# A change to a kernel

A Trainium2 kernel in raw Bass. Each change is traced through the code before it is run; then its result is given, and at the end why.

## The inputs

From the reference program:

~~~python
kernel_name = 'mk_seq_preln_d1_jaxref_r8_11cc29'
~~~

The reference program's inputs, by name, type and shape:

~~~text
L0_attn_x: float32 [4, 256, 512]
L0_attn_in_proj_w: float32 [18560, 512]
L0_attn_conv_w: float32 [10240, 1, 4]
L0_attn_conv_b: float32 [10240]
L0_attn_dt_bias: float32 [128]
L0_attn_A_log: float32 [128]
L0_attn_D: float32 [128]
L0_attn_norm_w: float32 [8192]
L0_attn_out_proj_w: float32 [512, 8192]
L0_ffn_w1: float32 [1792, 512]
L0_ffn_w1_scale: float32 [14, 4]
L0_ffn_w3: float32 [1792, 512]
L0_ffn_w3_scale: float32 [14, 4]
L0_ffn_w2: float32 [512, 1792]
L0_ffn_w2_scale: float32 [4, 14]
~~~

## The kernel

This version passes the check below. Parts that the changes do not touch are left out, as marked.

~~~python
from contextlib import ExitStack
import concourse.bass as bass
from concourse import mybir
F32 = mybir.dt.float32
F32R = mybir.dt.float32r
BF16 = mybir.dt.bfloat16
ALU = mybir.AluOpType
ACT = mybir.ActivationFunctionType
AX = mybir.AxisListType.X
P = 128
B, S, HID = 4, 256, 512
H, HD, N, G, K = 128, 64, 128, 8, 4
INTER = H * HD
TOK = B * S
HALF = TOK // 2
TT = TOK // P
KD = HID // P
TILES = INTER // P
TPG = TILES // G
PAR = K + 3
FF = 1792
FC = 256
NFC = FF // FC
QB = 128
FP8_MAX = 448.0
EPS = 1e-5
UNITS = 6
SLOT = [0, 1, 2, 3, 0, 1]
class Tally:
    def __init__(self, sem, start, step, window=0):
        self.sem, self.start, self.step, self.win = sem, start, step, window
    def at(self, g, j, n):
        return g * (TPG * self.step + self.win) + j * self.step + (self.start + n)
    def window(self, g, n):
        return g * (TPG * self.step + self.win) + (TPG * self.step + self.start + n)
def over_tiles(eng, step, window):
    with eng.Fori(0, G - 1) as g:
        with eng.Fori(0, TPG // 2) as p:
# ... lines 39 to 41 left out
    with eng.Fori(0, TPG // 2 - 1) as p:
        step(G - 1, 2 * p, 0, True, True)
        step(G - 1, 2 * p + 1, 1, True, True)
    step(G - 1, TPG - 2, 0, True, False)
    step(G - 1, TPG - 1, 1, False, False)
    window(G - 1, False)
def over_chunks(eng, chunk):
    with eng.Fori(0, NFC // 2) as p:
        chunk(2 * p, 0, True)
        chunk(2 * p + 1, 1, True)
# ... lines 52 to 58 stand in the diff
        def sem(name):
            return ctx.enter_context(nc.semaphore(name))
        xhi = sb("xhi", [P, KD, TOK], F32R)
        xlo = sb("xlo", [P, KD, TOK], F32R)
        gated = sb("gated", [P, TPG, TOK])
        resid = sb("resid", [P, TT, HID])
        wo_hi = sb("wo_hi", [P, TPG, HID], F32R)
        wo_lo = sb("wo_lo", [P, TPG, HID], F32R)
        wo_raw = sb("wo_raw", [P, HID])
        w_raw = sb("w_raw", [P, 2, HID])
        w_hi = sb("w_hi", [P, 2, 2, HID], F32R)
        w_lo = sb("w_lo", [P, 2, 2, HID], F32R)
        g_hi = sb("g_hi", [P, 2, 4, P], F32R)
        g_lo = sb("g_lo", [P, 2, 4, P], F32R)
        v = sb("v", [P, 2, HALF])
        hs = sb("hs", [P, 2, TOK])
        gate = sb("gate", [P, 2, TOK])
        xdt = sb("xdt", [P, TT, P])
# ... lines 77 to 95 stand in the diff
        minus_half = sb("minus_half", [P, TT])
        rg = sb("rg", [P, TT])
        qs = sb("qs", [P, 2, 4])
        qr = sb("qr", [P, 2, 4])
        flat = gated[:, :, :].rearrange("p a f -> p (a f)")
        xn = flat[:, 0:2 * HID].rearrange("p (a f) -> p a f", a=2)
        pre = [flat[:, i * TOK:(i + 1) * TOK] for i in range(TPG)]
# ... lines 103 to 106 left out
        rev, revrem = dte[:, 0:HALF], dte[:, HALF:TOK]
        r_part = flat[:, 4 * TOK:6 * TOK].bitcast(BF16)[:, 0:3 * TOK].rearrange("p (k f) -> p k f", k=3)
        neg_part = flat[:, 6 * TOK:8 * TOK].bitcast(BF16)[:, 0:3 * TOK].rearrange("p (k f) -> p k f", k=3)
        rev_part = pre[0].bitcast(BF16)[:, 0:3 * HALF].rearrange("p (k f) -> p k f", k=3)
        f_raw = [M[:, 0:2, :].rearrange("p a f -> p (a f)"), M[:, 2:4, :].rearrange("p a f -> p (a f)"),
                 cb[:, 0:2, :].rearrange("p a f -> p (a f)")]
        fh = flat[:, 3 * TOK:4 * TOK].rearrange("p (a f) -> p a f", a=4)
# ... lines 114 to 122 left out
        def bank(name):
            return ctx.enter_context(nc.psum_tensor(name, [P, HALF], F32))
        proj = [bank("proj0"), bank("proj1")]
        diff = [bank("diff0"), bank("diff1")]
        ybank = [bank("y0"), bank("y1")]
        trb = bank("trb")
        misc = bank("misc")
        xbank = proj + diff
        bc_banks = ((diff, proj), (proj, diff))
        s_x = [sem(f"x{t}_loaded") for t in range(TT)]
        s_par = sem("params_loaded")
        s_wdt = sem("wdt_loaded")
        s_ffs = sem("ffn_scales_loaded")
        s_const = sem("consts_made")
        s_wdt_split = sem("wdt_split")
# ... lines 138 to 146 left out
        s_dtv = sem("dt_biased")
# ... lines 148 to 152 left out
        s_expa = sem("exp_a_log")
# ... lines 154 to 159 left out
        s_rows = sem("rows_stored")
        s_raw = [sem("w_raw0_loaded"), sem("w_raw1_loaded")]
        s_rowq = [sem("rows_even_loaded"), sem("rows_odd_loaded")]
        s_out = sem("out_stored")
        split = Tally(sem("w_split"), 6, 2, 2)
        upper = Tally(sem("w_upper"), 6, 2, 2)
        ready = Tally(sem("proj_ready"), 8, 4, 4)
        taken = Tally(sem("proj_taken"), 8, 4, 4)
        tap = Tally(sem("tap_done"), 6, 2, 4)
        convs = Tally(sem("conv_inner"), 12, 4, 8)
        tanh = Tally(sem("tanh_done"), 8, 4, 4)
        silu = Tally(sem("silu_done"), 6, 2, 4)
# ... lines 172 to 180 stand in the diff
        sqs = Tally(sem("squares_done"), 0, 2)
        sacc = Tally(sem("squares_added"), 2, 2)
        woraw = Tally(sem("wo_raw_loaded"), 0, 16)
        woscaled = Tally(sem("wo_scaled"), 0, 1)
        wohi = Tally(sem("wo_upper"), 0, 1)
        wolo = Tally(sem("wo_lower"), 1, 1)
        varr = Tally(sem("var_ready"), 0, 0, 1)
        rdone = Tally(sem("rms_done"), 0, 0, 2)
        rroot = Tally(sem("rms_root"), 0, 0, 1)
        zeroed = Tally(sem("squares_zeroed"), 1, 0, 1)
        ghi = Tally(sem("g_upper"), 1, 0, 16)
        glo = Tally(sem("g_lower"), 2, 0, 16)
        gused = Tally(sem("g_used"), 2, 0, 16)
        oadded = Tally(sem("out_added"), 2, 0, TT)
        cbr = Tally(sem("cb_ready"), 1, 0, 1)
        cbd = Tally(sem("cb_done"), 3, 0, 3)
# ... lines 197 to 211 left out
        def halves(t, h):
            return t[:, h * HALF:(h + 1) * HALF]
        def per_batch(ap):
            return ap.rearrange("p (b s) -> p b s", b=2)
        @block.sync
        def _(sp):
            for t in range(TT):
# ... lines 219 to 226 stand in the diff
                for i in range(2):
                    if before is not None:
                        sp.wait_ge(split.sem, before + (i - 1))
                    sp.dma_start(w_raw[:, i, :], win[n, i, :, :]).then_inc(s_raw[i], 16)
# ... lines 231 to 249 stand in the diff
                sp.dma_start(wo_raw[:, :], wout[TPG * g + j, :, :]).then_inc(woraw.sem, 16)
                if nxt:
                    sp.wait_ge(dready.sem, dready.at(g, j, 1))
                    load_rows(TPG * g + j + 1, 1 - par_)
                if nxt2:
                    load_pair(9 * g + j + 3, split.at(g, j, 0))
            def window(g, nxt):
                if nxt:
                    load_pair(9 * g + 11, split.window(g, 0))
            over_tiles(sp, step, window)
            sp.wait_ge(yready.sem, yready.window(G - 1, 0))
            sp.wait_ge(mdone.sem, mdone.window(G - 1, 0))
            def load_ffn(c, first):
                for w, src in enumerate((w1, w3, w2)):
                    if not first:
                        sp.wait_ge(f_hid, 3 * c + w - 2)
                        sp.wait_ge(f_lod, 3 * c + w - 2)
                    sp.dma_start(f_raw[w], src[c, :, :]).then_inc(f_ld[w], 16)
            sp.dma_start(s1_sb[:, :, :, :], s1.partition_broadcast(P)).then_inc(s_ffs, 16)
            sp.dma_start(s3_sb[:, :, :, :], s3.partition_broadcast(P)).then_inc(s_ffs, 16)
            sp.dma_start(s2_sb[:, :, :, :], s2.partition_broadcast(P)).then_inc(s_ffs, 16)
            load_ffn(0, True)
            with sp.Fori(1, NFC) as c:
                load_ffn(c, False)
            for t in range(TT):
                sp.wait_ge(f_acc, TT * (NFC - 1) + t + 3)
                sp.dma_start(out[t * P:(t + 1) * P, :], resid[:, t, :]).then_inc(s_out, 16)
            sp.wait_ge(s_out, 16 * TT)
        @block.gpsimd
        def _(pool):
            e = nc.gpsimd
            pool.sem_inc(gdone.sem, 2)
            pool.sem_inc(sacc.sem, 2)
            pool.sem_inc(glo.sem, 2)
# ... lines 284 to 297 stand in the diff
                cols = slice(first, first + count)
# ... lines 299 to 306 stand in the diff
            e.tensor_tensor(wo_lo[:, 0, :], wdt_raw, wo_hi[:, 0, :].bitcast(F32), ALU.subtract)\
                .then_inc(s_wdt_split, 1)
            def split_piece(slot, i, parts):
                pool.wait_ge(upper.sem, parts + (i + 1))
# ... lines 311 to 317 left out
            wholes = ((acum, rem, r_part), (rev, revrem, rev_part))
# ... lines 319 to 326 left out
            def step(g, j, par_, nxt, nxt2):
# ... lines 328 to 330 left out
                e.tensor_tensor(wo_lo[:, bass.ds(j, 1), :].rearrange("p a f -> p (a f)"), wo_raw[:, :],
                                wo_hi[:, bass.ds(j, 1), :].rearrange("p a f -> p (a f)").bitcast(F32),
# ... lines 333 to 335 left out
                for h in range(2):
                    pool.wait_ge(ysum.sem, ysum.at(g, j, h + 1))
                    pool.wait_ge(taken.sem, taken.at(g, j, 0))
                    e.tensor_tensor(gated[:, bass.ds(j, 1), h * HALF:(h + 1) * HALF],
                                    hs[:, par_:par_ + 1, h * HALF:(h + 1) * HALF],
                                    gate[:, par_:par_ + 1, h * HALF:(h + 1) * HALF], ALU.mult)\
                        .then_inc(gdone.sem, 1)
                for h in range(2 if nxt else 0):
                    pool.wait_ge(gdone.sem, gdone.at(g, j, h + 1))
                    pool.wait_ge(sacc.sem, sacc.at(g, j, h - 1))
                    pool.sem_inc(s_held_p)
                    one = gated[:, bass.ds(j, 1), h * HALF:(h + 1) * HALF]
                    e.tensor_tensor(sq[:, h:h + 1, :], one, one, ALU.mult).then_inc(sqs.sem, 1)
                pool.wait_ge(zeroed.sem, zeroed.at(g, 0, 0))
                for h in range(2):
                    pool.wait_ge(sqs.sem, sqs.at(g, j, h + 1))
                    pool.wait_ge(sacc.sem, sacc.at(g, j, h - 1))
                    e.tensor_tensor(halves(sqacc, h), halves(sqacc, h), sq[:, h, :], ALU.add)\
                        .then_inc(sacc.sem, 1)
            def window(g, nxt):
                def lower(i):
                    t, kk = i // 2, i % 2
                    pool.wait_ge(ghi.sem, ghi.window(g, i + 1))
                    if i == 0:
                        pool.wait_ge(gdone.sem, gdone.window(g, 0))
                    pool.wait_ge(gused.sem, gused.window(g, i - 1))
                    e.tensor_tensor(g_lo[:, kk, :, :], gated[:, 4 * kk:4 * kk + 4, t * P:(t + 1) * P],
                                    g_hi[:, kk, :, :].bitcast(F32), ALU.subtract).then_inc(glo.sem, 1)
                for i in range(16):
                    lower(i)
                    if i == 3:
                        pool.wait_ge(rdone.sem, rdone.window(g, 1))
                        e.tensor_tensor(rg[:, :], rg[:, :], minus_half[:, :], ALU.pow).then_inc(rroot.sem, 1)
                    if i in (8, 10) and nxt:
                        split_piece(1, i // 10, split.window(g, 0))
                    if not nxt:
                        if i == 5:
                            pool.wait_ge(s_ffs, 48)
                        if i in (5, 9):
                            dequantise(0, i // 8)
                        if i in (7, 11):
                            ffn_lower(0, 0, i // 8)
                        if i >= 4 and i % 2 == 0:
                            roots(n2, i // 2 - 1, i // 2 - 2, 1)
                if not nxt:
                    for t in range(TT - 2, TT):
                        roots(n2, t + 1, t, 1)
            def dequantise(c, w):
                sc = (s1_sb, s3_sb, s2_sb)[w]
                pool.wait_ge(f_ld[w], 16 * c + 16)
                if w < 2:
                    raw = f_raw[w].rearrange("p (k n f) -> p n k f", k=KD, n=2)
                    scale = sc[:, bass.ds(c, 1), :, :].rearrange("p a n k -> p (a n) k")
                else:
                    raw = f_raw[w].rearrange("p (k n f) -> p k n f", k=2, n=4)
                    scale = sc[:, bass.ds(c, 1), :, :].rearrange("p a k n -> p (a k) n")
                shape = list(raw.shape)
                e.tensor_tensor(raw, raw, scale.unsqueeze(3).broadcast_to(shape), ALU.mult).then_inc(f_deq, 1)
# ... lines 394 to 401 left out
                for w in range(2 if nxt else 0):
                    dequantise(c + 1, w)
                    ffn_lower(c + 1, 1 - par_, w)
            over_chunks(pool, chunk)
# ... lines 406 to 412 stand in the diff
                e.copy(xhi[:, :, t * P:(t + 1) * P],
                       xbank[t % 4][:, :].rearrange("p (k f) -> p k f", k=KD)).then_inc(n["upper"], 1)
            def upper_pair(slot, n):
# ... lines 416 to 419 left out
            e.copy(wo_hi[:, 0, :], wdt_raw).then_inc(s_wdt_split, 1)
            upper_pair(0, 0)
            for t in range(TT):
# ... lines 423 to 429 stand in the diff
            def tap3(h, weights, nready, vfree, banks=proj):
                act.wait_ge(ready.sem, nready)
                if vfree is not None:
                    act.wait_ge(silu.sem, vfree)
                act.wait_ge(s_halved, 2)
                act.sem_inc(s_held_a)
                e.activation(v[:, h, :], banks[h][:, :], ACT.Identity, bias=weights(K), scale=weights(K - 1))\
                    .then_inc(tap.sem, 1)
            def tile_weights(t):
                return lambda k: par_sb[:, bass.ds(t, 1), k:k + 1].rearrange("p a b -> p (a b)")
            def bc_weights(g, i):
                return lambda k: parbc_sb[:, bass.ds(g, 1), i, k:k + 1].rearrange("p a b -> p (a b)")
# ... lines 442 to 444 left out
            def gate_tanh(dst, h, nready):
                act.wait_ge(ready.sem, nready)
                e.activation(halves(dst, h), proj[h][:, :], ACT.Tanh, scale=0.5).then_inc(tanh.sem, 1)
# ... lines 448 to 450 left out
            act.wait_ge(s_dtv, 2)
            e.activation(dte, dtv, ACT.Abs).then_inc(s_abs, 1)
            act.wait_ge(s_abs, 1)
            e.activation(dtq, dte, ACT.Tanh, scale=0.5).then_inc(s_th, 1)
            act.wait_ge(s_th, 1)
            e.activation(dte, dte, ACT.Exp, scale=-1.0).then_inc(s_exp, 1)
# ... lines 457 to 474 left out
            e.copy(rev, misc[:, :]).then_inc(s_cumread, 1)
            act.wait_ge(s_cumread, 3)
            e.copy(r_part[:, 0, :], acum).then_inc(s_part[0], 1)
            e.copy(rev_part[:, 0, :], rev).then_inc(s_part[0], 1)
# ... lines 479 to 481 left out
            e.activation(neg_part[:, 0, :], r_part[:, 0, :], ACT.Copy, scale=-1.0).then_inc(s_part[0], 1)
# ... lines 483 to 485 left out
            e.copy(rev_part[:, 1, :], revrem).then_inc(s_part[1], 1)
# ... lines 487 to 490 left out
            e.activation(neg_part[:, 1, :], r_part[:, 1, :], ACT.Copy, scale=-1.0).then_inc(s_part[1], 1)
            hs_tanh(bc[:, 1, :], 0, 7)
            act.wait_ge(s_part[2], 2)
            e.activation(neg_part[:, 2, :], r_part[:, 2, :], ACT.Copy, scale=-1.0).then_inc(s_part[2], 1)
            hs_tanh(bc[:, 1, :], 1, 8)
            upper_pair(1, 2)
# ... lines 497 to 515 stand in the diff
                decay(2)
                decay(3)
                if nxt:
                    tap3(1, w, ready.at(g, j, 2), silu.at(g, j, 0))
                    act.wait_ge(gdone.sem, gdone.at(g, j, 0))
                    hs_tanh(hs[:, 1 - par_, :], 0, taken.at(g, j, 1))
# ... lines 522 to 528 stand in the diff
                act.wait_ge(woraw.sem, woraw.at(g, j, 16))
                act.wait_ge(gused.sem, gused.at(g, 0, 0))
                e.activation(wo_raw[:, :], wo_raw[:, :], ACT.Copy,
                             scale=par_sb[:, bass.ds(TPG * g + j, 1), K + 2:K + 3].rearrange("p a b -> p (a b)"))\
# ... lines 533 to 536 left out
                e.copy(wo_hi[:, bass.ds(j, 1), :].rearrange("p a f -> p (a f)"), wo_raw[:, :])\
                    .then_inc(wohi.sem, 1)
                if not nxt:
                    for h in range(2):
                        act.wait_ge(gdone.sem, gdone.at(g, j, h + 1))
                        act.wait_ge(sacc.sem, sacc.at(g, j, h - 1))
                        e.activation(sq[:, h:h + 1, :], gated[:, bass.ds(j, 1), h * HALF:(h + 1) * HALF],
                                     ACT.Square).then_inc(sqs.sem, 1)
            def window(g, nxt):
                def g_upper(i):
                    t, kk = i // 2, i % 2
                    if i == 0:
                        act.wait_ge(gdone.sem, gdone.window(g, 0))
                    act.wait_ge(gused.sem, gused.window(g, i - 1))
                    act.wait_ge(glo.sem, glo.window(g, i - 1))
                    e.copy(g_hi[:, kk, :, :], gated[:, 4 * kk:4 * kk + 4, t * P:(t + 1) * P]).then_inc(ghi.sem, 1)
                if nxt:
                    act.wait_ge(yready.sem, yready.window(g, 0))
                    bc_tile(g + 1, 0, ready.window(g, 0), taken.window(g, 0), silu.window(g, 0))
                g_upper(0)
                g_upper(1)
                if nxt:
                    bc_tile(g + 1, 1, ready.window(g, 0), taken.window(g, 0), silu.window(g, 0))
                for i in range(2, 16):
                    g_upper(i)
                    if i == 7 and nxt:
                        upper_pair(1, 9 * g + 11)
                    if not nxt:
                        if i in (6, 10):
                            weights_upper(0, 0, i // 8)
                        if i >= 7 and i % 2:
                            x_upper(n2, (i - 7) // 2)
                if not nxt:
                    for t in range(TT - 3, TT):
                        x_upper(n2, t)
# ... lines 572 to 578 left out
            def tanh_half(c, t):
                act.wait_ge(f_gu, TT * c + t + 1)
                act.wait_ge(f_guf, TT * c + t + 1)
                e.activation(fh[:, t % 2, :], proj[t % 2][:, 0:FC], ACT.Tanh, scale=0.5).then_inc(f_th, 1)
            tanh_half(0, 0)
            def chunk(c, par_, nxt):
                def h_upper(t):
                    act.wait_ge(f_tr, TT * c + t + 3)
                    act.wait_ge(f_y, TT * c + t + 1)
                    e.copy(ht_hi[:, t % 2, :, :], diff[t % 2][:, 0:FC].rearrange("p (a f) -> p a f", a=2))\
# ... lines 589 to 601 left out
        def _(pe):
# ... lines 603 to 608 left out
            pe.sem_inc(yready.sem, 1)
            pe.sem_inc(gused.sem, 2)
            pe.sem_inc(f_tr, 2)
            pe.sem_inc(f_y, 2)
            def turn_x(n, t, src):
# ... lines 614 to 616 left out
                for k in range(KD):
                    mm = e.transpose(xbank[t % 4][:, k * P:(k + 1) * P], src[:, k * P:(k + 1) * P], ident[:, :])
                mm.then_inc(n["turned"], 1)
            pe.wait_ge(s_const, 7)
# ... lines 621 to 623 left out
            for h in range(2):
                pe.wait_ge(n1["lower"], TT // 2 * (h + 1))
                for k in range(KD):
                    mm = three(ybank[h][:, :], wo_hi[:, 0, k * P:(k + 1) * P], wo_lo[:, 0, k * P:(k + 1) * P],
                               xhi[:, k, h * HALF:(h + 1) * HALF], xlo[:, k, h * HALF:(h + 1) * HALF],
                               k == 0, k == KD - 1)
                mm.then_inc(s_dtp, 1)
            def project(slot, piece, h, nsplit, nfree, banks=proj):
# ... lines 632 to 634 left out
                for k in range(KD):
                    mm = three(banks[h][:, :], w_hi[:, slot, piece, k * P:(k + 1) * P],
                               w_lo[:, slot, piece, k * P:(k + 1) * P],
                               xhi[:, k, h * HALF:(h + 1) * HALF], xlo[:, k, h * HALF:(h + 1) * HALF],
                               k == 0, k == KD - 1)
                mm.then_inc(ready.sem, 1)
# ... lines 641 to 645 left out
            dt_turned = (trb, misc)
            for h in range(2):
                pe.wait_ge(s_dtc, h + 1)
                for c in range(TT // 2):
                    first = h * HALF + c * P
                    mm = e.transpose(dt_turned[h][:, c * P:(c + 1) * P], dt_heads[:, first:first + P], ident[:, :])
                mm.then_inc(s_dtt, 1)
            for n in range(1, CUM_AFTER + 1):
                first_unit(n)
            pe.wait_ge(s_dta, 1)
            for c in range(TT):
                mm = e.matmul(ybank[c // 4][:, (c % 4) * P:(c % 4 + 1) * P], dta[:, c * P:(c + 1) * P],
                              upto[:, :], start=True, stop=True)
# ... lines 659 to 665 stand in the diff
            def cbs(nsilu):
                pe.wait_ge(silu.sem, nsilu)
                for b in range(B):
                    first, second = 2 * b * P, (2 * b + 1) * P
                    cols = slice(b * P, (b + 1) * P)
                    e.matmul(diff[0][:, cols], bc[:, 0, first:first + P], bc[:, 1, first:first + P], start=True, stop=True)
                    e.matmul(diff[1][:, cols], bc[:, 0, first:first + P], bc[:, 1, second:second + P], start=True, stop=True)
                    mm = e.matmul(misc[:, cols], bc[:, 0, second:second + P], bc[:, 1, second:second + P], start=True, stop=True)
                mm.then_inc(cbr.sem, 1)
# ... lines 675 to 681 stand in the diff
                    pe.wait_ge(xdts.sem, xdts.at(g, j, h))
                    for c in range(4):
                        mm = e.transpose(trb[:, c * P:(c + 1) * P],
                                         t[:, h * HALF + c * P:h * HALF + (c + 1) * P], ident[:, :])
# ... lines 686 to 698 stand in the diff
                    pe.wait_ge(mdone.sem, mdone.at(g, j, 2))
                    pe.wait_ge(xdts.sem, xdts.at(g, j, 2))
                    pe.wait_ge(ysum.sem, ysum.at(g, j, 0))
                    pe.wait_ge(oadded.sem, oadded.at(g, 0, 0))
                    for b in range(B):
                        for head in range(2):
                            mm = e.matmul(ybank[b // 2][head * HD:(head + 1) * HD, (b % 2) * S:(b % 2) * S + P],
                                          xdt[:, 2 * b, head * HD:(head + 1) * HD],
                                          M[:, SLOT[head], b * P:(b + 1) * P], start=True, stop=True)
                    mm.then_inc(yready.sem, 1)
                def y_second():
                    pe.wait_ge(mdone.sem, mdone.at(g, j, 6))
                    for b in range(B):
                        for part in range(2):
                            for head in range(2):
                                mm = e.matmul(
                                    ybank[b // 2][head * HD:(head + 1) * HD, (b % 2) * S + P:(b % 2 + 1) * S],
                                    xdt[:, 2 * b + part, head * HD:(head + 1) * HD],
                                    M[:, SLOT[2 + 2 * part + head], b * P:(b + 1) * P],
                                    start=(part == 0), stop=(part == 1))
# ... lines 719 to 725 stand in the diff
                if nxt:
                    unit(0)
                turn(1)
                exponents(2)
# ... lines 730 to 736 left out
                    unit(2)
                    unit(3)
                y_second()
            def window(g, nxt):
# ... lines 741 to 750 stand in the diff
                mm.then_inc(varr.sem, 1)
                pe.wait_ge(wolo.sem, wolo.window(g, 0))
                pe.wait_ge(ysum.sem, ysum.window(g, 0))
                for i in range(16):
                    t, kk = i // 2, i % 2
                    pe.wait_ge(glo.sem, glo.window(g, i + 1))
                    if kk == 0 and t >= 2:
                        pe.wait_ge(oadded.sem, oadded.window(g, t - 1))
                    for k in range(4):
                        first, last = kk == 0 and k == 0, kk == 1 and k == 3
                        kt = 4 * kk + k
                        o = ybank[t % 2][:, :]
                        e.matmul(o, g_hi[:, kk, k, :], wo_hi[:, kt, :], start=first, stop=False)
                        e.matmul(o, g_hi[:, kk, k, :], wo_lo[:, kt, :], start=False, stop=False)
                        mm = e.matmul(o, g_lo[:, kk, k, :], wo_hi[:, kt, :], start=False, stop=last)
                    mm.then_inc(gused.sem, 1)
                    if i == 9 and nxt:
                        pe.wait_ge(rdone.sem, rdone.window(g, 1))
                        cbs(silu.window(g, 4))
                    if not nxt and kk and t >= 2:
                        turn_x(n2, t - 2, hs[:, t % 2, 0:HID])
                if not nxt:
                    for t in range(TT - 2, TT):
                        turn_x(n2, t, hs[:, t % 2, 0:HID])
            over_tiles(pe, step, window)
            pe.wait_ge(n2["lower"], TT)
            def gate_up(c, par_, t):
                pe.wait_ge(f_lod, 3 * c + 2)
                pe.wait_ge(f_guf, TT * c + t + 1)
                for w in range(2):
                    for k in range(KD):
                        mm = three(proj[t % 2][:, w * FC:(w + 1) * FC],
# ... lines 783 to 785 left out
                mm.then_inc(f_gu, 1)
            gate_up(0, 0, 0)
            def chunk(c, par_, nxt):
                def down(t):
# ... lines 790 to 792 left out
                    for k in range(2):
                        mm = three(ybank[t % 2][:, :], ht_hi[:, t % 2, k, :], ht_lo[:, t % 2, k, :],
                                   f_hi[par_][2][:, k * HID:(k + 1) * HID], f_lo[par_][2][:, k * HID:(k + 1) * HID],
                                   k == 0, k == 1)
                    mm.then_inc(f_y, 1)
                for t in range(TT):
# ... lines 799 to 806 left out
                    for k in range(2):
                        mm = e.transpose(diff[t % 2][:, k * P:(k + 1) * P], fh[:, 2 + t % 2, k * P:(k + 1) * P], ident[:, :])
                    mm.then_inc(f_tr, 1)
# ... lines 810 to 812 left out
        def _(dve):
            e = nc.vector
            links = [0]
            def link(ins):
# ... lines 817 to 822 stand in the diff
            dve.sem_inc(f_guf, 2)
            dve.sem_inc(f_htl, 2)
            dve.sem_inc(f_acc, 2)
            def moments(t):
                link(e.bn_stats(stats[:, t % 2, :], resid[:, t, :]))
                e.bn_aggr(mv[:, t, :], stats[:, t % 2, :]).then_inc(s_mv, 1)
            def variances(n, nmv, first, count):
                dve.wait_ge(s_mv, nmv)
                cols = slice(first, first + count)
                e.tensor_scalar(rstd[:, cols], mv[:, cols, 1:2].rearrange("p t a -> p (t a)"), EPS, None, ALU.add)\
                    .then_inc(n["var"], 1)
            def normalise(dst, t):
                return e.tensor_scalar(dst, resid[:, t, :], mv[:, t, 0:1], rstd[:, t:t + 1],
                                       ALU.subtract, ALU.mult)
# ... lines 837 to 856 left out
            dve.wait_ge(s_par, 64)
            e.tensor_scalar(par_sb[:, :, 0:K + 1], par_sb[:, :, 0:K + 1], 0.5, None, ALU.mult).then_inc(s_halved, 1)
            e.tensor_scalar(parbc_sb[:, :, :, :], parbc_sb[:, :, :, :], 0.5, None, ALU.mult).then_inc(s_halved, 1)
            def conv_rest(h, weights, ntap, nconv, between=(), banks=proj):
                dve.wait_ge(tap.sem, ntap)
                dst, src = per_batch(v[:, h, :]), per_batch(banks[h][:, :])
                for d in range(1, K):
                    if d > 1:
                        dve.wait_ge(convs.sem, nconv + (d - 1))
                    e.scalar_tensor_tensor(dst[:, :, d:S], src[:, :, 0:S - d], weights(K - 1 - d),
                                           dst[:, :, d:S], ALU.mult, ALU.add)\
# ... lines 868 to 870 left out
            def tile_weights(t):
                return lambda k: par_sb[:, bass.ds(t, 1), k:k + 1].rearrange("p a b -> p (a b)")
            def bc_weights(g, i):
                return lambda k: parbc_sb[:, bass.ds(g, 1), i, k:k + 1].rearrange("p a b -> p (a b)")
            def hs_silu(dst, h, ntanh):
                dve.wait_ge(tanh.sem, ntanh)
                e.scalar_tensor_tensor(halves(dst, h), halves(dst, h), 1.0, v[:, h, :], ALU.add, ALU.mult)\
                    .then_inc(silu.sem, 1)
            def gate_silu(dst, h, ntanh):
                dve.wait_ge(tanh.sem, ntanh)
                e.scalar_tensor_tensor(halves(dst, h), halves(dst, h), 1.0, proj[h][:, :], ALU.add, ALU.mult)\
# ... lines 882 to 888 left out
            w = tile_weights(0)
            conv_rest(0, w, 1, 0)
            dt_turned = (trb, misc)
            for h in range(2):
# ... lines 893 to 899 stand in the diff
            hs_silu(hs[:, 0, :], 0, 1)
            hs_silu(hs[:, 0, :], 1, 2)
            gate_silu(gate[:, 0, :], 0, 3)
            dve.wait_ge(s_u, 1)
            link(e.scalar_tensor_tensor(dte, dtu, -1.0, dte, ALU.add, ALU.subtract))
            link(e.scalar_tensor_tensor(dtq, dtq, 1.0, dte, ALU.add, ALU.mult))
            dve.wait_ge(s_ln, 1)
            link(e.scalar_tensor_tensor(dtq, dtq, -0.5, dtl, ALU.mult, ALU.add))
            link(e.scalar_tensor_tensor(dtq, dtv, 0.0, dtq, ALU.max, ALU.add))
            dt_flat = dt[:, :, :].rearrange("p t f -> p (t f)")
# ... lines 910 to 916 stand in the diff
            bc_tile(0, 1, 2, 4, 4, bc_banks[0][1])
            def cbs_kept(ncb):
                dve.wait_ge(cbr.sem, ncb)
                mask = upto[:, :].unsqueeze(1).broadcast_to([P, B, P])
                for kind, src in enumerate((diff[0], diff[1], misc)):
                    if kind == 1:
                        ins = e.tensor_copy(cb[:, kind, :], src[:, :])
                    else:
                        ins = e.tensor_tensor(cb[:, kind, :].rearrange("p (b f) -> p b f", b=B),
                                              src[:, :].rearrange("p (b f) -> p b f", b=B), mask, ALU.mult)
                    ins.then_inc(cbd.sem, 1)
            cbs_kept(1)
            def step(g, j, par_, nxt, nxt2):
                t = TPG * g + j
                y = hs[:, par_, :]
                def times_dt(h):
                    dve.wait_ge(turned.sem, turned.at(g, j, h + 1))
                    if h == 0:
                        dve.wait_ge(yready.sem, yready.at(g, j, 0))
                    src = trb[:, :].rearrange("p (c a f) -> p c a f", c=4, a=2)
                    dst = xdt[:, 4 * h:4 * h + 4, :].rearrange("p c (a f) -> p c a f", a=2)
# ... lines 938 to 951 stand in the diff
                weigh(1)
                times_dt(1)
                if nxt:
# ... lines 955 to 968 left out
                for h in range(2):
                    dve.wait_ge(yready.sem, yready.at(g, j, h + 2))
                    e.scalar_tensor_tensor(halves(y, h), halves(y, h), own(K + 1), ybank[h][:, :],
                                           ALU.mult, ALU.add).then_inc(ysum.sem, 1)
            def window(g, nxt):
                if nxt:
                    for i in range(2):
                        bc_tile(g + 1, i, tap.window(g, 0), convs.window(g, 0), tanh.window(g, 0),
                                bc_banks[1][i])
                dve.wait_ge(varr.sem, varr.window(g, 1))
                e.tensor_scalar(rg[:, :], misc[:, 0:TT], 1.0 / (4 * TPG * P), EPS, ALU.mult, ALU.add)\
                    .then_inc(rdone.sem, 1)
                e.memset(sqacc[:, :], 0.0).then_inc(zeroed.sem, 1)
                dve.wait_ge(rroot.sem, rroot.window(g, 1))
                e.tensor_scalar(rg[:, :], rg[:, :], 0.5, None, ALU.mult).then_inc(rdone.sem, 1)
                dve.wait_ge(rdone.sem, rdone.window(g, 2))
                for t in range(TT):
                    dve.wait_ge(gused.sem, gused.window(g, 2 * t + 2))
                    dve.wait_ge(oadded.sem, oadded.window(g, t - 1))
                    e.scalar_tensor_tensor(resid[:, t, :], ybank[t % 2][:, :], rg[:, t:t + 1], resid[:, t, :],
                                           ALU.mult, ALU.add).then_inc(oadded.sem, 1)
                    if t == 3 and nxt:
                        cbs_kept(cbr.window(g, 1))
                    if not nxt:
                        dve.wait_ge(oadded.sem, oadded.window(g, t + 1))
                        moments(t)
                        variances(n2, TT + t + 1, t, 1)
                        if t == 0:
                            dve.wait_ge(gdone.sem, gdone.window(g, 0))
                        else:
                            second_norm(t - 1)
                        if t >= 3:
                            x_lower(n2, t - 3)
                if not nxt:
                    second_norm(TT - 1)
                    for t in range(TT - 3, TT):
                        x_lower(n2, t)
# ... lines 1006 to 1012 left out
            def quantise(t, buf, blocks, link):
# ... lines 1014 to 1016 left out
                link(e.tensor_scalar(q, q, 1.0 / FP8_MAX, 1e-12, ALU.mult, ALU.add))
                link(e.reciprocal(qr[:, t % 2, 0:blocks], q))
                scale = q.unsqueeze(2).broadcast_to([P, blocks, QB])
                over = qr[:, t % 2, 0:blocks].unsqueeze(2).broadcast_to([P, blocks, QB])
                link(e.tensor_tensor(x3, x3, over, ALU.mult))
                return e.tensor_tensor(x3, x3, scale, ALU.mult)
            over_tiles(dve, step, window)
            CHAIN = 5
            def hidden(c, t):
# ... lines 1026 to 1033 left out
                chain(e.scalar_tensor_tensor(g2, g2, 1.0, proj[t % 2][:, 0:FC], ALU.add, ALU.mult))
                dve.wait_ge(f_tr, n + 1)
                e.scalar_tensor_tensor(h, g2, 0.5, proj[t % 2][:, FC:2 * FC], ALU.mult, ALU.mult)\
# ... lines 1037 to 1041 left out
            def chunk(c, par_, nxt):
                def h_lower(t):
                    dve.wait_ge(f_hth, TT * c + t + 1)
                    e.tensor_tensor(ht_lo[:, t % 2, :, :], diff[t % 2][:, 0:FC].rearrange("p (a f) -> p a f", a=2),
                                    ht_hi[:, t % 2, :, :].bitcast(F32), ALU.subtract).then_inc(f_htl, 1)
                def add_y(t):
                    dve.wait_ge(f_y, TT * c + t + 3)
                    dve.wait_ge(f_acc, TT * c + t + 2)
                    e.tensor_tensor(resid[:, t, :], resid[:, t, :], ybank[t % 2][:, :], ALU.add).then_inc(f_acc, 1)
# ... lines 1051 to 1060 left out
def kernel(**inputs):
# ... lines 1062 to 1066 left out
    x = a["attn_x"].reshape(TOK, HID)
# ... lines 1068 to 1070 left out
    for t in range(1, TILES):
        order.append(_np.stack([hs[t], gate[t]]))
        if t % TPG == 0:
            order.append(_np.stack([bm[t // TPG], cm[t // TPG]]))
# ... lines 1075 to 1083 left out
    ordered = {
        "x": x, "win": _np.stack(order), "wdt": w[-1], "par": par, "parbc": parbc,
        "dt_bias": a["attn_dt_bias"], "a_log": a["attn_A_log"],
# ... lines 1087 to 1093 left out
    for name, val in ordered.items():
        val = _np.ascontiguousarray(val)
        arrays[f"in_{name}"] = val
        args.append(nc.dram_tensor(f"in_{name}", val.shape, _mybir.dt.from_np(val.dtype), kind="ExternalInput").ap())
    args.append(nc.dram_tensor("out_0", (TOK, HID), _mybir.dt.float32, kind="ExternalOutput").ap())
    mamba_ffn(nc, *args)
    r = _run(nc, [arrays], core_ids=[0])
    return r.results[0]["out_0"].reshape(B, S, HID)
~~~

## The check

Each version is built for the chip and then run in the instruction-level simulator with its race detector on. The run must end, and the outputs must be finite and agree with the reference within bounds. A version can fail by a data race, a semaphore race, a deadlock, NaN or inf, wrong values, a read of memory that it has not written, or a refusal by the build. The simulator fills memory that was never written with NaN and refuses most reads of bytes that still belong to an earlier tile.

## Change 1, to the kernel above

~~~diff
--- before.py
+++ after.py
@@ -52,7 +52,7 @@
     chunk(NFC - 1, 0, False)
 def mamba_ffn(nc, x, win, wdt, par, parbc, dt_bias, a_log, wout, w1, w3, w2, s1, s3, s2, out):
     rows_r = nc.dram_tensor("rows_r", (3, H, TOK), BF16, kind="Internal").ap()
-    rows_l = nc.dram_tensor("rows_l", (3, H, 3 * HALF), BF16, kind="Internal").ap()
+    rows_l = nc.dram_tensor("rows_l", (3, B, H, 3, P), BF16, kind="Internal").ap()
     with ExitStack() as ctx:
         def sb(name, shape, dt=F32):
             return ctx.enter_context(nc.sbuf_tensor(name, shape, dt))
@@ -77,19 +77,17 @@
         M = sb("M", [P, 4, HALF])
         bc = M[:, :, :].rearrange("p (a u) f -> p a (u f)", a=2)
         cb = sb("cb", [P, 3, HALF])
-        row_r = sb("row_r", [64, 2, TOK], BF16)
-        row_l = sb("row_l", [64, 2, 3 * HALF], BF16)
+        row_r = sb("row_r", [P, 2, 2, TOK], BF16)
+        row_l = sb("row_l", [P, 2, 2, 3 * P], BF16)
         sq = sb("sq", [P, 2, HALF])
+        after, bias_bc, nega_bc = [sq[:, 0, i * P:(i + 1) * P] for i in range(3)]
         sqacc = sb("sqacc", [P, TOK])
         dt = sb("dt", [P, TT, H])
         ident = sb("ident", [P, P])
         upto = sb("upto", [P, P])
-        after = sb("after", [P, P])
         ones = sb("ones", [P, 1])
         par_sb = sb("par_sb", [P, TILES, PAR])
         parbc_sb = sb("parbc_sb", [P, G, 2, K + 1])
-        bias_bc = sb("bias_bc", [P, H])
-        nega_bc = sb("nega_bc", [P, H])
         stats = sb("stats", [P, 2, 6])
         mv = sb("mv", [P, TT, 2])
         rstd = sb("rstd", [P, TT])
@@ -172,9 +170,8 @@
         turned = Tally(sem("hs_transposed"), 0, 2)
         xdts = Tally(sem("xdt_done"), 1, 2)
         dready = Tally(sem("diff_ready"), 0, UNITS)
-        dtaken = Tally(sem("diff_taken"), 2, UNITS)
-        edone = Tally(sem("exp_done"), 0, 4)
-        mdone = Tally(sem("decay_done"), 0, UNITS)
+        edone = Tally(sem("exp_done"), 0, UNITS)
+        mdone = Tally(sem("decay_done"), 2, UNITS)
         yready = Tally(sem("y_ready"), 1, 3)
         ysum = Tally(sem("y_summed"), 2, 2)
         gdone = Tally(sem("gated_done"), 2, 2)
@@ -219,8 +216,8 @@
                 sp.dma_start(resid[:, t, :], x[t * P:(t + 1) * P, :]).then_inc(s_x[t], 16)
                 if t == 1:
                     sp.dma_start(wdt_raw, wdt).then_inc(s_wdt, 16)
-                    sp.dma_start(bias_bc[:, :], dt_bias.partition_broadcast(P)).then_inc(s_par, 16)
-                    sp.dma_start(nega_bc[:, :], a_log.partition_broadcast(P)).then_inc(s_par, 16)
+                    sp.dma_start(bias_bc, dt_bias.partition_broadcast(P)).then_inc(s_par, 16)
+                    sp.dma_start(nega_bc, a_log.partition_broadcast(P)).then_inc(s_par, 16)
             sp.dma_start(par_sb[:, :, :], par).then_inc(s_par, 16)
             sp.dma_start(parbc_sb[:, :, :, :], parbc).then_inc(s_par, 16)
             def load_pair(n, before):
@@ -231,19 +228,22 @@
             for n in range(3):
                 load_pair(n, 2 * n if n else None)
             def load_rows(t, par_):
-                o = 32 * par_
-                sp.dma_start(row_r[o:o + 3, :, :], rows_r[:, bass.ds(2 * t, 2), :]).then_inc(s_rowq[par_], 16)
-                sp.dma_start(row_l[o + 3:o + 6, :, :], rows_l[:, bass.ds(2 * t, 2), :]).then_inc(s_rowq[par_], 16)
+                sp.dma_start(row_r[0:3, par_, :, :], rows_r[:, bass.ds(2 * t, 2), :]).then_inc(s_rowq[par_], 16)
+                for k in range(3):
+                    sp.dma_start(row_l[3 + 4 * k:7 + 4 * k, par_, :, :].rearrange("b h f -> b (h f)"),
+                                 rows_l[k, :, bass.ds(2 * t, 2), :, :].rearrange("b h q f -> b (h q f)"))\
+                        .then_inc(s_rowq[par_], 16)
             for k in range(3):
                 sp.wait_ge(s_part[k], 3)
                 sp.dma_start(rows_r[k, :, :], r_part[:, k, :]).then_inc(s_rows, 16)
-                sp.dma_start(rows_l[k, :, HALF:2 * HALF], rev_part[:, k, :]).then_inc(s_rows, 16)
+                sp.dma_start(rows_l[k, :, :, 1, :].rearrange("b h l -> h b l"),
+                             rev_part[:, k, :].rearrange("h (b l) -> h b l", b=B)).then_inc(s_rows, 16)
                 for z in range(2):
-                    sp.dma_start(rows_l[k, :, 2 * z * HALF:(2 * z + 1) * HALF].rearrange("h (b l) -> h b l", b=B),
+                    sp.dma_start(rows_l[k, :, :, 2 * z, :].rearrange("b h l -> h b l"),
                                  neg_part[:, k, :].rearrange("h (b z l) -> h z b l", z=2, b=B)[:, z, :, :])\
                         .then_inc(s_rows, 16)
             sp.wait_ge(s_rows, 16 * 12)
-            sp.wait_ge(s_const, 9)
+            sp.wait_ge(s_const, 13)
             load_rows(0, 0)
             def step(g, j, par_, nxt, nxt2):
                 sp.wait_ge(wolo.sem, wolo.at(g, j, 0))
@@ -284,14 +284,14 @@
             pool.sem_inc(wolo.sem, 1)
             e.memset(ident[:, :], 0.0).then_inc(s_const, 1)
             e.memset(upto[:, :], 1.0).then_inc(s_const, 1)
-            e.memset(after[:, :], 1.0).then_inc(s_const, 1)
+            e.memset(after, 1.0).then_inc(s_const, 1)
             e.memset(minus_half[:, :], -0.5).then_inc(s_const, 1)
             pool.wait_ge(s_const, 4)
             e.affine_select(out=ident[:, :], in_=ident[:, :], compare_op=ALU.not_equal, fill=1.0,
                             base=0, pattern=[[-1, P]], channel_multiplier=1).then_inc(s_const, 1)
             e.affine_select(out=upto[:, :], in_=upto[:, :], compare_op=ALU.is_ge, fill=0.0,
                             base=0, pattern=[[1, P]], channel_multiplier=-1).then_inc(s_const, 1)
-            e.affine_select(out=after[:, :], in_=after[:, :], compare_op=ALU.is_gt, fill=0.0,
+            e.affine_select(out=after, in_=after, compare_op=ALU.is_gt, fill=0.0,
                             base=0, pattern=[[-1, P]], channel_multiplier=1).then_inc(s_const, 1)
             def roots(n, at, first, count):
                 pool.wait_ge(n["var"], at)
@@ -299,8 +299,15 @@
                 e.tensor_tensor(rstd[:, cols], rstd[:, cols], minus_half[:, cols], ALU.pow).then_inc(n["rstd"], 1)
             roots(n1, 1, 0, TT // 2)
             roots(n1, 2, TT // 2, TT // 2)
-            e.memset(row_r[:, :, :], 1.0).then_inc(s_const, 1)
-            e.memset(row_l[:, :, :], 1.0).then_inc(s_const, 1)
+            e.memset(row_r[:, :, :, :], 0.0).then_inc(s_const, 1)
+            e.memset(row_l[:, :, :, :], 0.0).then_inc(s_const, 1)
+            pool.wait_ge(s_const, 9)
+            e.memset(row_l[0:3, :, :, :], 1.0).then_inc(s_const, 1)
+            columns = row_r[:, :, :, :].rearrange("p a h (b f) -> p (a h) b f", b=B)
+            for k in range(3):
+                pool.wait_ge(s_const, 10 + k)
+                e.affine_select(out=columns, in_=columns, compare_op=ALU.not_equal, fill=1.0, base=-3 - 4 * k,
+                                pattern=[[0, 4], [-1, B], [0, S]], channel_multiplier=1).then_inc(s_const, 1)
             e.memset(ones[:, :], 1.0).then_inc(s_const, 1)
             e.memset(sqacc[:, :], 0.0).then_inc(zeroed.sem, 1)
             pool.wait_ge(s_wdt_split, 1)
@@ -406,7 +413,6 @@
         @block.scalar
         def _(act):
             e = nc.scalar
-            act.sem_inc(dtaken.sem, 2)
             act.sem_inc(ghi.sem, 1)
             def x_upper(n, t):
                 act.wait_ge(n["turned"], t + 1)
@@ -423,7 +429,7 @@
                 x_upper(n1, t)
             upper_pair(1, 1)
             act.wait_ge(s_par, 64)
-            e.activation(nega_bc[:, :], nega_bc[:, :], ACT.Exp).then_inc(s_expa, 1)
+            e.activation(nega_bc, nega_bc, ACT.Exp).then_inc(s_expa, 1)
             for h in range(2):
                 act.wait_ge(s_dtp, h + 1)
                 e.copy(halves(dt_heads, h), ybank[h][:, :]).then_inc(s_dtc, 1)
@@ -497,19 +503,9 @@
             def step(g, j, par_, nxt, nxt2):
                 def decay(q):
                     act.wait_ge(dready.sem, dready.at(g, j, q + 1))
-                    e.activation(M[:, SLOT[q], :], diff[q % 2][:, :], ACT.Exp).then_inc(dtaken.sem, 1)
-                def decays(q):
-                    for n in (q, q + 1):
-                        act.wait_ge(dready.sem, dready.at(g, j, n + 1))
-                        if n == q:
-                            act.wait_ge(yready.sem, yready.at(g, j, 0 if q == 0 else 1))
-                        e.activation(M[:, SLOT[n], :], diff[n % 2][:, :], ACT.Relu, scale=-1.0)\
-                            .then_inc(dtaken.sem, 1)
-                    for n in (q, q + 1):
-                        act.wait_ge(dtaken.sem, dtaken.at(g, j, n + 1))
-                        e.activation(M[:, SLOT[n], :], M[:, SLOT[n], :], ACT.Exp, scale=-1.0)\
-                            .then_inc(edone.sem, 1)
-                decays(0)
+                    e.activation(diff[q % 2][:, :], diff[q % 2][:, :], ACT.Exp).then_inc(edone.sem, 1)
+                decay(0)
+                decay(1)
                 w = tile_weights(TPG * g + j + 1)
                 if nxt:
                     tap3(0, w, ready.at(g, j, 1), silu.at(g, j, -1))
@@ -522,7 +518,8 @@
                 if nxt2:
                     act.wait_ge(ready.sem, ready.at(g, j, 0))
                     upper_pair(par_, 9 * g + j + 3)
-                decays(4)
+                decay(4)
+                decay(5)
                 if nxt:
                     hs_tanh(hs[:, 1 - par_, :], 1, taken.at(g, j, 2))
                     gate_tanh(gate[:, 1 - par_, :], 0, ready.at(g, j, 3))
@@ -659,7 +656,7 @@
             mm.then_inc(s_cum, 1)
             for b in range(B):
                 mm = e.matmul(misc[:, b * P:(b + 1) * P], dta[:, 2 * b * P:(2 * b + 1) * P],
-                              after[:, :], start=True, stop=True)
+                              after, start=True, stop=True)
             mm.then_inc(s_cum, 1)
             for n in range(CUM_AFTER + 1, 8):
                 first_unit(n)
@@ -675,7 +672,6 @@
             pe.wait_ge(s_cumread, 3)
             cbs(6)
             def step(g, j, par_, nxt, nxt2):
-                o = 32 * par_
                 t = hs[:, par_, :]
                 def turn(h):
                     pe.wait_ge(silu.sem, silu.at(g, j, h - 1) if par_ else silu.at(g, j, 0))
@@ -686,13 +682,11 @@
                     mm.then_inc(turned.sem, 1)
                 def exponents(q):
                     kind, head = q // 2, q % 2
-                    pe.wait_ge(dtaken.sem, dtaken.at(g, j, q - 1))
-                    for b in range(B):
-                        lc = (2 * b + (kind > 0)) * P
-                        mm = e.matmul(diff[q % 2][:, b * P:(b + 1) * P],
-                                      row_l[o:o + 6, head, kind * HALF + b * P:kind * HALF + (b + 1) * P],
-                                      row_r[o:o + 6, head, lc:lc + P], start=True, stop=True)
-                    mm.then_inc(dready.sem, 1)
+                    pe.wait_ge(mdone.sem, mdone.at(g, j, q - 1))
+                    at_l = row_r[:, par_, head, :].rearrange("p (b z l) -> p z b l", b=B, z=2)[:, int(kind > 0), :, :]
+                    e.matmul(diff[q % 2][:, :].rearrange("p (b l) -> p b l", b=B),
+                             row_l[:, par_, head, kind * P:(kind + 1) * P], at_l,
+                             start=True, stop=True).then_inc(dready.sem, 1)
                 def unit(n):
                     project(1 - par_, n // 2, n % 2, split.at(g, j, n // 2 - 1), taken.at(g, j, n - 1))
                 def y_first():
@@ -719,7 +713,7 @@
                         if b % 2:
                             mm.then_inc(yready.sem, 1)
                 turn(0)
-                pe.wait_ge(s_rowq[par_], (TPG * 16) * g + 16 * j + (32 - 16 * par_))
+                pe.wait_ge(s_rowq[par_], (TPG * 32) * g + 32 * j + (64 - 32 * par_))
                 pe.wait_ge(cbd.sem, cbd.at(g, 0, 0))
                 exponents(0)
                 exponents(1)
@@ -741,10 +735,10 @@
                 if nxt:
                     for n in range(4):
                         if n == 2:
-                            pe.wait_ge(dtaken.sem, dtaken.window(g, 0))
+                            pe.wait_ge(mdone.sem, mdone.window(g, 0))
                         project(1, n // 2, n % 2, split.window(g, n // 2 - 1), taken.window(g, min(n - 1, 0)),
                                 bc_banks[1][n // 2])
-                pe.wait_ge(s_const, 10)
+                pe.wait_ge(s_const, 14)
                 pe.wait_ge(sacc.sem, sacc.window(g, 0))
                 for t in range(TT):
                     mm = e.matmul(misc[:, t:t + 1], sqacc[:, t * P:(t + 1) * P], ones[:, :], start=True, stop=True)
@@ -817,6 +811,7 @@
                 ins.then_inc(s_dve, 1)
                 links[0] += 1
                 dve.wait_ge(s_dve, links[0])
+            dve.sem_inc(mdone.sem, 2)
             dve.sem_inc(xdts.sem, 1)
             dve.sem_inc(ysum.sem, 2)
             dve.sem_inc(oadded.sem, 2)
@@ -893,7 +888,7 @@
                 dve.wait_ge(s_dtt, h + 1)
                 e.tensor_tensor(halves(dtv, h).rearrange("p (t f) -> p t f", t=4),
                                 dt_turned[h][:, :].rearrange("p (t f) -> p t f", t=4),
-                                bias_bc[:, :].unsqueeze(1).broadcast_to([P, 4, H]), ALU.add).then_inc(s_dtv, 1)
+                                bias_bc.unsqueeze(1).broadcast_to([P, 4, H]), ALU.add).then_inc(s_dtv, 1)
             conv_rest(1, w, 2, 2)
             dve.wait_ge(s_exp, 1)
             e.tensor_scalar(dtu, dte, 1.0, None, ALU.add).then_inc(s_u, 1)
@@ -910,7 +905,7 @@
             link(e.tensor_scalar(dt_flat, dtq, 100.0, 0.0, ALU.min, ALU.max))
             dve.wait_ge(s_expa, 1)
             e.scalar_tensor_tensor(dta.rearrange("p (t f) -> p t f", t=TT), dt[:, :, :], -1.0,
-                                   nega_bc[:, :].unsqueeze(1).broadcast_to([P, TT, H]), ALU.mult, ALU.mult)\
+                                   nega_bc.unsqueeze(1).broadcast_to([P, TT, H]), ALU.mult, ALU.mult)\
                 .then_inc(s_dta, 1)
             gate_silu(gate[:, 0, :], 1, 4)
             bc_tile(0, 0, 2, 4, 4, bc_banks[0][0])
@@ -938,14 +933,13 @@
                     scale = dt[:, 4 * h:4 * h + 4, bass.ds(2 * t, 2)].unsqueeze(3).broadcast_to([P, 4, 2, HD])
                     e.tensor_tensor(dst, src, scale, ALU.mult).then_inc(xdts.sem, 1)
                 def weigh(q):
-                    if q // 2 == 1:
-                        dve.wait_ge(dtaken.sem, dtaken.at(g, j, q + 1))
-                    else:
-                        dve.wait_ge(edone.sem, edone.at(g, j, q + 1 if q < 2 else q - 1))
+                    dve.wait_ge(edone.sem, edone.at(g, j, q + 1))
                     if q == 0:
                         dve.wait_ge(cbd.sem, cbd.at(g, 0, 0))
-                    e.tensor_tensor(M[:, SLOT[q], :], M[:, SLOT[q], :], cb[:, q // 2, :], ALU.mult)\
-                        .then_inc(mdone.sem, 1)
+                    if q == 4:
+                        dve.wait_ge(yready.sem, yready.at(g, j, 1))
+                    e.scalar_tensor_tensor(M[:, SLOT[q], :], diff[q % 2][:, :], 1.0, cb[:, q // 2, :],
+                                           ALU.min, ALU.mult).then_inc(mdone.sem, 1)
                 w = tile_weights(t + 1)
                 times_dt(0)
                 weigh(0)
~~~

### Trace

1. Hunks in order.
 - `rows_l` becomes (3, B, H, 3, P) in DRAM.
 - `row_r` and `row_l` become full-partition tiles with a parity axis. `after`, `bias_bc` and `nega_bc` become slices of `sq[:, 0, ...]`.
 - `dtaken` goes, `edone` steps by 6, and `mdone` starts at 2.
 - The parameter DMAs use the new names.
 - `load_rows` issues four DMAs. The `rows_l` stores are reshaped, and SP waits for `s_const` 13.
 - Pool zeroes both row tiles, sets ones in `row_l[0:3]` and draws three indicator bands.
 - ACT takes `Exp` in place in `diff`; the relu pairs go.
 - PE does one matmul per exponent and waits on `mdone`. The row wait and the `s_const` 14 wait change.
 - DVE seeds `mdone`, and `weigh` reads PSUM with `min` then `mult`.

2. Space. `row_r` was 2·1024·2 = 4096 B per partition and is now 8192. `row_l` was 2·1536·2 = 6144 and is now 2·2·384·2 = 3072. That is 1024 B more, against three 512 B tiles removed, so SBUF use falls by 512 B.

3. Do the aliases in `sq` collide? The columns 0:128, 128:256 and 256:384 are disjoint. The printed writers of `sq` are Pool's squares and ACT's `Square`. Both follow `gdone`, which follows `ysum`, then `yready` of PE's tile. PE's read of `after` and DVE's reads of `bias_bc` and `nega_bc` precede that on their own queues, with `s_cum` and `s_dta` used onward. Lines 103 to 106, which place the dt scratch, are left out; no printed line puts any of it in `sq`.

4. Constants. Four memsets give 4, three selects 7, two zero memsets 9. Pool waits 9, writes ones in `row_l[0:3]` (10), then the selects wait 10, 11, 12 and give 11, 12, 13; `ones` gives 14. SP's 13 therefore covers all writes to the rows, and PE's 14 covers `ones`. The explicit waits also order the Q7 cores, which the Trainium skill's GPSIMD page says consecutive Pool instructions do not.

5. Indicator values. The select tests p − 3 − 4k − b against zero and fills 1.0 where equal. For k = 0 partitions 3..6 mark batches 0..3, for k = 1 partitions 7..10, and for k = 2 partitions 11..14. The view is [128, 4, 4, 256], which matches pattern counts 4, B, S. Partitions 15..127 are zero in both tiles, so the K = 128 contraction reads no unwritten byte, in either parity.

6. Row stores and loads. `rev_part[:, k, :]` viewed h, b, l is [128, 4, 128], equal to the destination `rows_l[k, :, :, 1, :]` viewed h, b, l. The z stores go to kinds 0 and 2 with the same shape. The count remains 3·4 = 12 DMAs, as `16 * 12` expects. A load takes [4, 2, 3, 128] to [4, 768], and the destination is `row_l[3 + 4k : 7 + 4k, par_]` of [4, 2, 384]. Head stride 384 and kind stride 128 agree with `kind * P`.

7. Row semaphore. A load gives 64. Tile 0 waits for 64, tile 1 for 32 + 32 = 64 on the odd one, tile 2 for 64 + 64 = 128, tile 63 (g = 7, j = 7) for 1792 + 224 + 32 = 2048 = 32 loads. Each is the full total of the DMAs issued so far on that parity, so partial counts from the four DMAs cannot pass it. Reuse: the load for tile t+1 waits for `dready.at(g, j, 1)`, which comes after all exponents of tile t−1 on PE.

8. Exponent matmul. lhsT is [128, 128] bf16 and rhs is [128, 4, 128] after choosing z. The output is [128, 4, 128] fp32, one full bank. The result at (s, b, l) is the sum of three r parts plus the three l parts of batch b only. That is the former six-row product, with the same batch placement. Matmuls start at partition 0, with N = 512, which is legal.

9. Bank rotation. `exponents(q)` waits for 6t + 2 + q − 1, so 6t + q − 1 weighs are done. For q = 2 that is `weigh(0)`, the last reader of `diff[0]`. For q = 0 at t = 0 the wait is 1 and the seed gives 2. For q = 0 at t = 1 it is 7, so five weighs, through q = 4 in `diff[0]`. The chain PE, ACT (`dready`), DVE (`edone`), PE (`mdone`) is closed, so no two engines share the bank.

10. M slots. `weigh(4)` rewrites slot 0 and waits for `yready.at(g, j, 1)`, meaning y_first has finished; `weigh(5)` follows on DVE. `weigh(0)` follows `times_dt(0)`, which waits for the preceding tile's three `yready`. `bc` lives in M: `weigh(0)` waits for `cbd.at(g, 0, 0)`, after the cb matmuls. In the window PE waits for `mdone.window(g, 0)` before the n = 2 projection into `diff`. y_first asks for 2 + 2 and y_second for 2 + 6, matching the new start.

11. Does the new DVE-to-PE edge close a cycle? `exponents(2)` needs `weigh(0)`, which needs `turn(0)`, `exponents(0)` and ACT's `decay(0)`, all earlier. `exponents(4)` needs `weigh(2)`; its place on DVE (lines 955 to 968) and PE's lines 730 to 736 are left out. Printed ACT order has `decay(2)`, `decay(3)` ahead of `tap3(1, ...)`, and units 2 and 3 come late on PE. A cycle would come, for example, from gate work before `weigh(2)`, which no printed line shows.

12. Operand rules. ACT reads and writes fp32 PSUM, which is allowed. `weigh` has one PSUM tensor (`diff`) and one SBUF tensor (`cb`), within the one-PSUM-input limit of the Trainium skill's PSUM page.

13. Values. Formerly kinds 0 and 2 gave exp(−relu(−x)) = exp(min(x, 0)). Now they give min(exp(x), 1), which is equal. In the masked triangle x is positive, and a sum of 128 steps may pass 88, so `Exp` may produce inf in `diff`. `ALU.min` with 1.0 turns inf into 1 before the multiply by the zero of `cb`, so no inf·0 arises and the output remains finite. Whether x reaches that size depends on inputs not printed. The check as stated demands finite outputs; an inf in scratch is the remaining exposure, and kind 1 has x ≤ 0.

14. Weighing. Layout, counts, banks and slots close. The riskiest access is ACT's in-place `Exp` on unclamped exponents, closed for the data by `ALU.min, ALU.mult` in `weigh`. The second is the omitted order around `weigh(2)`. The forecast is a pass, with a possible intermediate inf as the leading alternative.

Verdict before the run: it passes the check (chance of passing: 69 in 100).

### Result

The version produced NaN or inf.

~~~text
NonfiniteError: dt.float32@diff0_set:[[512, 128], [1, 512]]_acted has 9038 nonfinite elements, 13.7908935546875%
~~~

## Trying a fix

Step 13 of the trace named this exposure. The message's `diff0` is the bank of `decay(q)` for even `q`; `_acted` points to ACT's output, and 9038 is 13.79 percent of its 128 · 512 elements. ACT must clamp kinds 0 and 2 before `Exp`, since DVE's `min` comes too late.

~~~diff
--- before.py
+++ after.py
@@ -171,4 +171,5 @@
         xdts = Tally(sem("xdt_done"), 1, 2)
         dready = Tally(sem("diff_ready"), 0, UNITS)
+        clamped = Tally(sem("exponents_clamped"), 0, 4)
         edone = Tally(sem("exp_done"), 0, UNITS)
         mdone = Tally(sem("decay_done"), 2, UNITS)
@@ -504,5 +505,10 @@
                 def decay(q):
                     act.wait_ge(dready.sem, dready.at(g, j, q + 1))
-                    e.activation(diff[q % 2][:, :], diff[q % 2][:, :], ACT.Exp).then_inc(edone.sem, 1)
+                    if q // 2 != 1:
+                        e.activation(diff[q % 2][:, :], diff[q % 2][:, :], ACT.Relu, scale=-1.0)\
+                            .then_inc(clamped.sem, 1)
+                        act.wait_ge(clamped.sem, clamped.at(g, j, q + 1 if q < 2 else q - 1))
+                    e.activation(diff[q % 2][:, :], diff[q % 2][:, :], ACT.Exp,
+                                 scale=1.0 if q // 2 == 1 else -1.0).then_inc(edone.sem, 1)
                 decay(0)
                 decay(1)
~~~

`Relu` with scale -1.0 leaves a value of at least zero, so `Exp` with scale -1.0 gives at most 1. `clamped` rises by four per tile, with waits at 1, 2, 3 and 4, each met by ACT's own preceding instruction. It takes the semaphore that `dtaken` freed, and no SBUF. PE and DVE still wait through `dready` and `edone`. The remaining risk is a later fault, such as the omitted place of `weigh(2)`. Chance of passing: 80 in 100.

The patched version passed the check.

The pass confirms that the bound before `Exp` cures the overflow, and that the two-bank order, `weigh(2)` included, does not deadlock; the patched version was not run on a chip. Four of six exponents lose their single ACT pass, and `ALU.min` in `weigh` now has nothing to clamp there. "ACT must clamp" is too strong, since another engine could do so before `Exp`. "PE and DVE still wait through `dready`" is false: ACT and SP wait on it, PE waits on `mdone`.

## Why change 1 failed

The check lists "NaN or inf" among the failures without limiting it to the outputs, and the message objects to a scratch bank. Before the change, `decays` bounded the exponent with `ACT.Relu, scale=-1.0` ahead of `ACT.Exp, scale=-1.0`, over the masked triangle too.

By the code's arithmetic min(inf, 1) = 1, which the mask then zeroes, so a chip's output should be unharmed and only the checker objects. By the same arithmetic the patch should leave the outputs as they were: it removes the inf from the scratch bank. Neither was run on a chip.

The trace in hindsight. Step 13 found the place and the arithmetic, then discounted it: "The check as stated demands finite outputs; an inf in scratch is the remaining exposure". The check also lists "NaN or inf" as a failure of its own, not tied to the outputs, so an intermediate inf should have been weighed as a failure in itself. Step 14 rightly said that `ALU.min, ALU.mult` closes the access "for the data" and kept the inf as the leading alternative, but its forecast of a pass gave too little weight to the inf that ACT stores before DVE's `min`.

Step 13 also left the size of x to unseen inputs. The removed `ACT.Relu, scale=-1.0` stage, used for exactly q = 0, 1, 4, 5 and not for 2 and 3, showed which kinds needed a bound before `Exp`. The sums of up to 128 decay steps made overflow a serious prospect, which the trace itself stated.

The counts of steps 2, 4 and 7 hold: 512 B less SBUF, `s_const` 13 and 14, and 2048 as the last row wait. The order around `weigh(2)` in step 11 was a question over left-out lines; the patched version keeps the two banks and the `mdone` waits and ran to the end, so that order closes no cycle.

To carry over. When a change moves a clamp from before an `Exp` to after it, establish that the exponent is bounded over the masked elements too: the equality exp(min(x, 0)) = min(exp(x), 1) does not keep the stored intermediate finite, and this check looks at intermediates.
